# Attention PSUM reallocation: three ring banks, one head-accumulator bank, and the ACT evacuation moved ahead of the exponentials

A Trainium2 kernel in raw Bass, reviewed for correctness before it was run.

## The reference

~~~python
import numpy as np
import jax
import jax.numpy as jnp
def _softmax(x, axis=-1):
    return jax.nn.softmax(x, axis=axis)
def _gelu(x):
    return jax.nn.gelu(x, approximate=True)
def _silu(x):
    return jax.nn.silu(x)
def _sigmoid(x):
    return jax.nn.sigmoid(x)
def _layernorm(x, axis=-1, eps=1e-05):
    m = jnp.mean(x, axis=axis, keepdims=True)
    v = jnp.var(x, axis=axis, keepdims=True)
    return (x - m) / jnp.sqrt(v + eps)
def _scatter_add(tgt, idx, src, axis=0):
    return tgt.at[idx].add(src)
def _segment_sum(src, seg, n):
    return jax.ops.segment_sum(src, seg, n)
kernel_name = 'mk_macaron_d2_jaxref_r8_ce9458'
def setup_inputs(seed: int=0):
    np.random.seed(seed)
    _w = jnp.asarray
    def _L0_attn_setup():
        import jax, jax.numpy as jnp
        import numpy as np
        import math
        D_MODEL = 512
        NUM_HEADS = 32
        NUM_KV_HEADS = 8
        HEAD_DIM = D_MODEL // NUM_HEADS
        GROUP = NUM_HEADS // NUM_KV_HEADS
        SEQ_LEN = 256
        BATCH = 2
        ROPE_THETA = 10000.0
        def apply_rope(x, start_pos=0):
            b, h, s, hd = x.shape
            inv_freq = 1.0 / ROPE_THETA ** (jnp.arange(0, hd, 2, dtype=jnp.float32) / hd)
            pos = jnp.arange(start_pos, start_pos + s, dtype=jnp.float32)
            ang = pos[:, None] * inv_freq[None, :]
            cos = jnp.cos(ang).astype(x.dtype)
            sin = jnp.sin(ang).astype(x.dtype)
            xr = x[..., 0::2]
            xi = x[..., 1::2]
            out_r = xr * cos - xi * sin
            out_i = xr * sin + xi * cos
            return jnp.stack([out_r, out_i], axis=-1).reshape(b, h, s, hd)
        key = jax.random.key(seed)
        ks = jax.random.split(key, 5)
        qkv_dim = HEAD_DIM * (NUM_HEADS + 2 * NUM_KV_HEADS)
        scale = 1.0 / math.sqrt(D_MODEL)
        return {'x': jax.random.normal(ks[0], (BATCH, SEQ_LEN, D_MODEL), jnp.float32), 'w_qkv': jax.random.normal(ks[1], (qkv_dim, D_MODEL), jnp.float32) * scale, 'b_qkv': jax.random.normal(ks[2], (qkv_dim,), jnp.float32) * 0.01, 'w_o': jax.random.normal(ks[3], (D_MODEL, D_MODEL), jnp.float32) * scale, 'b_o': jax.random.normal(ks[4], (D_MODEL,), jnp.float32) * 0.01}
    _L0_attn_in = _L0_attn_setup()
    def _L0_ffn_setup():
        import jax, jax.numpy as jnp
        import numpy as np
        B, S, DIN, DOUT, R = (2, 256, 512, 512, 32)
        key = jax.random.key(seed)
        k1, k2, k3, k4, k5 = jax.random.split(key, 5)
        std = 1.0 / np.sqrt(R)
        return {'x': jax.random.normal(k1, (B, S, DIN), dtype=jnp.float32), 'W': jax.random.normal(k2, (DOUT, DIN), dtype=jnp.float32) * 0.02, 'lora_A': jax.random.normal(k3, (R, DIN), dtype=jnp.float32) * std, 'lora_B': jax.random.normal(k4, (DOUT, R), dtype=jnp.float32) * 0.01, 'magnitude': jax.random.uniform(k5, (DOUT,), dtype=jnp.float32) + 0.5}
    _L0_ffn_in = _L0_ffn_setup()
    def _L1_attn_setup():
        import jax, jax.numpy as jnp
        import numpy as np
        B, S, HIDDEN = (2, 256, 512)
        TP = 2
        PART = HIDDEN // TP
        NUM_HEADS = 16 // TP
        HEAD_DIM = PART // NUM_HEADS
        MASKED_BIAS = -10000.0
        key = jax.random.key(seed)
        k_x, k_wq, k_bq, k_wo, k_bo = jax.random.split(key, 5)
        x = jax.random.normal(k_x, (B, S, HIDDEN), dtype=jnp.float32)
        w_qkv = jax.random.normal(k_wq, (3 * PART, HIDDEN), dtype=jnp.float32) * 0.02
        b_qkv = jax.random.normal(k_bq, (3 * PART,), dtype=jnp.float32) * 0.02
        w_o = jax.random.normal(k_wo, (HIDDEN, PART), dtype=jnp.float32) * 0.02
        b_o = jax.random.normal(k_bo, (HIDDEN,), dtype=jnp.float32) * 0.02
        return {'x': x, 'w_qkv': w_qkv, 'b_qkv': b_qkv, 'w_o': w_o, 'b_o': b_o}
    _L1_attn_in = _L1_attn_setup()
    def _L1_ffn_setup():
        import jax, jax.numpy as jnp
        import numpy as np
        B, S, D, O, E, R = (2, 512, 512, 512, 8, 16)
        TOP_K = 2
        SCALING = 32.0 / 16.0
        key = jax.random.key(seed)
        k = jax.random.split(key, 6)
        x = jax.random.normal(k[0], (B, S, D), dtype=jnp.float32)
        W_base = jax.random.normal(k[1], (O, D), dtype=jnp.float32) * 0.02
        b_base = jax.random.normal(k[2], (O,), dtype=jnp.float32) * 0.02
        W_router = jax.random.normal(k[3], (E, D), dtype=jnp.float32) * 0.01
        lora_A = jax.random.normal(k[4], (E, R, D), dtype=jnp.float32) * (1.0 / np.sqrt(D))
        lora_B = jax.random.normal(k[5], (E, O, R), dtype=jnp.float32) * 0.02
        return {'x': x, 'W_base': W_base, 'b_base': b_base, 'W_router': W_router, 'lora_A': lora_A, 'lora_B': lora_B}
    _L1_ffn_in = _L1_ffn_setup()
    _d = {'L0_attn_x': _L0_attn_in['x'], 'L0_attn_w_qkv': _L0_attn_in['w_qkv'], 'L0_attn_b_qkv': _L0_attn_in['b_qkv'], 'L0_attn_w_o': _L0_attn_in['w_o'], 'L0_attn_b_o': _L0_attn_in['b_o'], 'L0_ffn_W': _L0_ffn_in['W'], 'L0_ffn_lora_A': _L0_ffn_in['lora_A'], 'L0_ffn_lora_B': _L0_ffn_in['lora_B'], 'L0_ffn_magnitude': _L0_ffn_in['magnitude'], 'L1_attn_w_qkv': _L1_attn_in['w_qkv'], 'L1_attn_b_qkv': _L1_attn_in['b_qkv'], 'L1_attn_w_o': _L1_attn_in['w_o'], 'L1_attn_b_o': _L1_attn_in['b_o'], 'L1_ffn_W_base': _L1_ffn_in['W_base'], 'L1_ffn_b_base': _L1_ffn_in['b_base'], 'L1_ffn_W_router': _L1_ffn_in['W_router'], 'L1_ffn_lora_A': _L1_ffn_in['lora_A'], 'L1_ffn_lora_B': _L1_ffn_in['lora_B']}
    _x0 = _d['L0_attn_x']
    _d['L0_attn_x'] = jax.random.normal(jax.random.fold_in(jax.random.key(seed), 1), (2, 1024, 512), dtype=_x0.dtype)
    del _x0
    return _d
def reference(L0_attn_x, L0_attn_w_qkv, L0_attn_b_qkv, L0_attn_w_o, L0_attn_b_o, L0_ffn_W, L0_ffn_lora_A, L0_ffn_lora_B, L0_ffn_magnitude, L1_attn_w_qkv, L1_attn_b_qkv, L1_attn_w_o, L1_attn_b_o, L1_ffn_W_base, L1_ffn_b_base, L1_ffn_W_router, L1_ffn_lora_A, L1_ffn_lora_B):
    def _L0_attn_ref(x, w_qkv, b_qkv, w_o, b_o):
        import jax, jax.numpy as jnp
        import numpy as np
        import math
        D_MODEL = 512
        NUM_HEADS = 32
        NUM_KV_HEADS = 8
        HEAD_DIM = D_MODEL // NUM_HEADS
        GROUP = NUM_HEADS // NUM_KV_HEADS
        SEQ_LEN = 256
        BATCH = 2
        ROPE_THETA = 10000.0
        def apply_rope(x, start_pos=0):
            b, h, s, hd = x.shape
            inv_freq = 1.0 / ROPE_THETA ** (jnp.arange(0, hd, 2, dtype=jnp.float32) / hd)
            pos = jnp.arange(start_pos, start_pos + s, dtype=jnp.float32)
            ang = pos[:, None] * inv_freq[None, :]
            cos = jnp.cos(ang).astype(x.dtype)
            sin = jnp.sin(ang).astype(x.dtype)
            xr = x[..., 0::2]
            xi = x[..., 1::2]
            out_r = xr * cos - xi * sin
            out_i = xr * sin + xi * cos
            return jnp.stack([out_r, out_i], axis=-1).reshape(b, h, s, hd)
        bs, seq_len, d_model = x.shape
        qkv = x @ w_qkv.T + b_qkv
        q_dim = NUM_HEADS * HEAD_DIM
        kv_dim = NUM_KV_HEADS * HEAD_DIM
        q, k, v = jnp.split(qkv, [q_dim, q_dim + kv_dim], axis=-1)
        q = q.reshape(bs, seq_len, NUM_HEADS, HEAD_DIM).transpose(0, 2, 1, 3)
        k = k.reshape(bs, seq_len, NUM_KV_HEADS, HEAD_DIM).transpose(0, 2, 1, 3)
        v = v.reshape(bs, seq_len, NUM_KV_HEADS, HEAD_DIM).transpose(0, 2, 1, 3)
        q = apply_rope(q, 0)
        k = apply_rope(k, 0)
        k = jnp.repeat(k, GROUP, axis=1)
        v = jnp.repeat(v, GROUP, axis=1)
        scores = jnp.einsum('bhqd,bhkd->bhqk', q, k) / math.sqrt(HEAD_DIM)
        causal = jnp.tril(jnp.ones((seq_len, seq_len), dtype=bool))
        scores = jnp.where(causal[None, None, :, :], scores, jnp.float32(-1e+20))
        attn = jax.nn.softmax(scores, axis=-1)
        out = jnp.einsum('bhqk,bhkd->bhqd', attn, v)
        out = out.transpose(0, 2, 1, 3).reshape(bs, seq_len, d_model)
        return out @ w_o.T + b_o
    def _L0_ffn_ref(x, W, lora_A, lora_B, magnitude):
        import jax, jax.numpy as jnp
        import numpy as np
        B, S, DIN, DOUT, R = (2, 256, 512, 512, 32)
        base = jnp.einsum('bsi,oi->bso', x, W)
        lora = jnp.einsum('bsr,or->bso', jnp.einsum('bsi,ri->bsr', x, lora_A), lora_B)
        eff_W = W + lora_B @ lora_A
        column_norm = jax.lax.stop_gradient(jnp.sqrt(jnp.sum(eff_W * eff_W, axis=1)))
        result = (base + lora) / column_norm[None, None, :]
        return result * magnitude[None, None, :]
    def _L1_attn_ref(x, w_qkv, b_qkv, w_o, b_o):
        import jax, jax.numpy as jnp
        import numpy as np
        B, S, HIDDEN = (2, 256, 512)
        TP = 2
        PART = HIDDEN // TP
        NUM_HEADS = 16 // TP
        HEAD_DIM = PART // NUM_HEADS
        MASKED_BIAS = -10000.0
        b, s, _ = x.shape
        qkv = x @ w_qkv.T + b_qkv
        q, k, v = jnp.split(qkv, 3, axis=-1)
        def to_heads(a):
            return a.reshape(b, s, NUM_HEADS, HEAD_DIM).transpose(0, 2, 1, 3)
        q, k, v = (to_heads(q), to_heads(k), to_heads(v))
        scores = jnp.einsum('bhfc,bhtc->bhft', k, q)
        causal = jnp.triu(jnp.ones((s, s), dtype=bool))
        scores = jnp.where(causal[None, None], scores, MASKED_BIAS)
        attn = jax.nn.softmax(scores, axis=-2)
        vals = jnp.einsum('bhft,bhfc->bhtc', attn, v)
        vals = vals.transpose(0, 2, 1, 3).reshape(b, s, PART)
        out = vals @ w_o.T + b_o
        return out
    def _L1_ffn_ref(x, W_base, b_base, W_router, lora_A, lora_B):
        import jax, jax.numpy as jnp
        import numpy as np
        B, S, D, O, E, R = (2, 512, 512, 512, 8, 16)
        TOP_K = 2
        SCALING = 32.0 / 16.0
        d = x.shape[-1]
        n_experts = W_router.shape[0]
        xf = x.reshape(-1, d)
        logits = xf @ W_router.T
        probs = jax.nn.softmax(logits, axis=-1)
        topk_p, topk_i = jax.lax.top_k(probs, TOP_K)
        topk_p = topk_p / jnp.sum(topk_p, axis=-1, keepdims=True)
        w = jnp.sum(jax.nn.one_hot(topk_i, n_experts, dtype=xf.dtype) * topk_p[..., None], axis=1)
        h = jnp.einsum('td,erd->ter', xf, lora_A)
        lora_out = jnp.einsum('ter,eor,te->to', h, lora_B, w) * SCALING
        base = x @ W_base.T + b_base
        return base + lora_out.reshape(x.shape[:-1] + (W_base.shape[0],))
    x = L0_attn_x
    x = x + 0.5 * _L0_ffn_ref(_layernorm(x, axis=-1), L0_ffn_W, L0_ffn_lora_A, L0_ffn_lora_B, L0_ffn_magnitude)
    x = x + _L0_attn_ref(_layernorm(x, axis=-1), L0_attn_w_qkv, L0_attn_b_qkv, L0_attn_w_o, L0_attn_b_o)
    x = x + 0.5 * _L0_ffn_ref(_layernorm(x, axis=-1), L0_ffn_W, L0_ffn_lora_A, L0_ffn_lora_B, L0_ffn_magnitude)
    x = x + 0.5 * _L1_ffn_ref(_layernorm(x, axis=-1), L1_ffn_W_base, L1_ffn_b_base, L1_ffn_W_router, L1_ffn_lora_A, L1_ffn_lora_B)
    x = x + _L1_attn_ref(_layernorm(x, axis=-1), L1_attn_w_qkv, L1_attn_b_qkv, L1_attn_w_o, L1_attn_b_o)
    x = x + 0.5 * _L1_ffn_ref(_layernorm(x, axis=-1), L1_ffn_W_base, L1_ffn_b_base, L1_ffn_W_router, L1_ffn_lora_A, L1_ffn_lora_B)
    return x
_drawn_inputs = setup_inputs
def setup_inputs(seed=0):
    import zlib
    import numpy as np
    out = dict(_drawn_inputs(seed))
    spreads = {}
    factors = {'L0_attn_b_qkv': 6.431,
     'L0_attn_b_o': 7.253,
     'L1_attn_w_qkv': 3.148,
     'L1_attn_b_qkv': 8.0,
     'L1_attn_b_o': 4.889,
     'L1_ffn_b_base': 5.083}
    for name, (base, spread) in spreads.items():
        noise = np.random.default_rng([zlib.crc32(name.encode()), seed]).standard_normal(out[name].shape)
        drawn = base * np.exp(spread * noise) if base else spread * noise
        out[name] = jnp.asarray(drawn.astype(out[name].dtype))
    for name, factor in factors.items():
        out[name] = (out[name] * factor).astype(out[name].dtype)
    return out
~~~

## The kernel before

This version passed the check below.

Parts that the change does not touch are left out, as marked.

~~~python
from contextlib import ExitStack
import numpy as np
import concourse.bass as bass
from concourse import mybir
F32 = mybir.dt.float32
F32R = mybir.dt.float32r
BF16 = mybir.dt.bfloat16
U32 = mybir.dt.uint32
ALU = mybir.AluOpType
ACT = mybir.ActivationFunctionType
AX = mybir.AxisListType
P = 128
BATCH, SEQ, D = 2, 1024, 512
NT = SEQ // P
KC = D // P
HALF = 512
EPS = 1e-5
EXPERTS, RANK = 8, 16
ER = EXPERTS * RANK
NEG = -1e30
AHEAD = 1.2
class Attention:
    def __init__(self, name, q_heads, kv_heads, dim, scale, unit_heads, rope):
        self.name, self.dim, self.scale, self.rope = name, dim, scale, rope
        self.unit_heads = unit_heads
# ... lines 26 to 51 left out
        self.plan_ring()
    def loads(self, rows):
        nq, nk = self.unit_heads, self.k_copies
        out = []
# ... lines 56 to 58 left out
    def feature_order(self):
        def blocks(first, heads):
            f = first + np.arange(heads * self.units * self.dim).reshape(self.units, heads, self.dim)
            return f.transpose(1, 0, 2).reshape(-1)
        return np.concatenate([blocks(0, self.unit_heads), blocks(self.q_feats, self.k_copies),
                               np.arange(self.qk_feats, self.feats)])
    def plan_ring(self):
# ... lines 66 to 73 left out
        done, due_m = 0, []
        def push(dst, upto):
            nonlocal done
            while done < min(upto, len(chunks)):
# ... lines 78 to 108 left out
LN_RANK = {FFN_A: 0, QKV0: 1, FFN_B: 2, MOE_A: 3, QKV1: 4, MOE_B: 5}
UPD_RANK = {FFN_A: 0, WO0: 1, FFN_B: 2, MOE_A: 3, WO1: 4, MOE_B: 5}
BIAS_RANK = {WO0: 0, MOE_A: 1, WO1: 2, MOE_B: 3}
MOE_RANK = {MOE_A: 0, MOE_B: 1}
CHAINS = [[FFN_A, QKV0], [WO0, FFN_B, MOE_A, QKV1], [WO1, MOE_B]]
ATT = {QKV0: A0, QKV1: A1}
WO_ATT = {WO0: A0, WO1: A1}
class Signal:
    def __init__(self, nc, ctx, name, per_seq):
        self.sem = ctx.enter_context(nc.semaphore(name))
# ... lines 119 to 121 left out
def build(nc, x_in, rope_cos, rope_sin, W, scratch, out):
    ctx = ExitStack()
    with ctx:
        def sb(name, shape, dt=F32):
            return ctx.enter_context(nc.sbuf_tensor(name, shape, dt))
# ... lines 127 to 199 left out
        def q_and_k(a, operands):
            return operands[:, 0:a.unit_heads, :], operands[:, a.unit_heads:, :]
        def values(a):
            w = a.dim + 1
            return v_mem[:, 0:NT * 8 * w].rearrange("p (t h w) -> p t h w", t=NT, h=8)
        def qkT(a):
            return qkT_mem[:, 0:a.blocks * 3 * SEQ].rearrange("p (r n s) -> p r n s", r=3, n=a.blocks)
        def qkT_flat(a):
            return qkT_mem[:, 0:a.blocks * 3 * SEQ].rearrange("p (n s) -> p n s", s=SEQ)
        bank = ctx.enter_context(nc.psum_tensor("bank", [P, 8, 512], F32))
        turn = [bank[:, 0, :], bank[:, 1, :]]
        prod = [bank[:, 2:4, :], bank[:, 4:6, :]]
        prod_flat = [p.rearrange("p n c -> p (n c)") for p in prod]
        partT = bank[:, 6:8, :].bitcast(BF16).rearrange("p n (b c) -> p (n b) c", c=P)
        scores = bank[:, 0:4, :]
        ring = [bank[:, 4, :], bank[:, 5, :]]
        heads = [bank[:, 6, :], bank[:, 7, :]]
        s_const = signal("const_ready", 0)
        s_pool = signal("pool_memsets", 0)
        gate_sum = signal("gate_sum", 2 * NT)
        staged = {n: ctx.enter_context(nc.semaphore(f"staged_{n}")) for n in ("wqkv0", "wo0", "base", "wqkv1", "wo1")}
        s_early = ctx.enter_context(nc.semaphore("tables_loaded"))
        s_w = ctx.enter_context(nc.semaphore("biases_loaded"))
        s_scratch = ctx.enter_context(nc.semaphore("dora_weight_stored"))
        s_ffn_in = ctx.enter_context(nc.semaphore("ffn_inputs_loaded"))
        s_eff = {n: ctx.enter_context(nc.semaphore(f"eff_{n}")) for n in
                 ("ab", "sum", "sq", "norm", "sqrt", "inv", "scale", "ready", "half_bias", "router_parts")}
        w_loaded = [signal(f"w_loaded{i}", 16 * 4) for i in range(2)]
        bqkv_loaded = signal("bqkv_loaded", 32)
        chunks_of = [2 if st == WO1 else KC for st in range(8)]
        w_hi_ready = signal("w_hi_ready", sum(chunks_of))
        w_ready = signal("w_ready", sum(chunks_of))
# ... lines 232 to 292 left out
        def _(sp):
# ... lines 294 to 309 left out
            def load_late():
                for dst, src in ((bx[WO0], W["bo0"]), (bx[WO1], W["bo1"]), (bx[MOE_A], W["bbase"])):
                    sp.dma_start(dst[:, :], src.partition_broadcast(P)).then_inc(s_w, 16)
                sp.dma_start(wlora[:, :], W["lora_b"]).then_inc(s_w, 16)
            def load_weights(b, st):
# ... lines 315 to 323 left out
            def chain(b, layers):
                for st in layers:
                    if st < MOE_B:
                        load_weights(b, st + 1)
                    elif b + 1 < BATCH:
                        load_weights(b + 1, FFN_A)
            def load_parts(a, dst, loads, u, sem):
                src = qkT(a)
                f = u * a.dim
                for i, part, first, n in loads:
                    sp.dma_start(dst[a.dim * i:a.dim * (i + 1), first:first + n, :],
                                 src[f:f + a.dim, part - 1, first:first + n, :]).then_inc(sem, 16)
            def load_operands(b, st, u):
                a, s = ATT[st], qs[st]
                if u >= 3:
                    sp.wait_ge(s["pv"].sem, s["pv"].at(b, (u - 2) * len(a.steps)))
                load_parts(a, aug_main(a, u), a.main_loads, u, s["main"][u % 3].sem)
            def load_rest(b, st, u):
                a, s = ATT[st], qs[st]
                if u >= 2:
                    sp.wait_ge(s["pv"].sem, s["pv"].at(b, (u - 1) * len(a.steps)))
                load_parts(a, aug_rest(u), a.rest_loads, u, s["rest"][u % 2].sem)
            def load_shift(b, st, u):
# ... lines 347 to 380 left out
                if b == 0:
                    load_late()
                attention(b, QKV0)
                chain(b, CHAINS[1])
                attention(b, QKV1)
                chain(b, CHAINS[2])
                store_x(b)
                if b + 1 < BATCH:
                    load_x(b + 1)
            for t in range(NT):
                sp.wait_ge(x_stored[t].sem, x_stored[t].at(BATCH, 0))
        @block.tensor
        def _(pe):
            mm = nc.tensor.matmul
            pe.wait_ge(s_ffn_in, 64)
            pe.wait_ge(s_const.sem, 8)
            for k in range(KC):
                mm(bank[:, k, :], dora_a[:, k * P:(k + 1) * P], dora_b, start=True, stop=True
                   ).then_inc(s_eff["ab"], 1)
            for k in range(KC):
                pe.wait_ge(s_eff["sq"], k + 1)
                last = mm(bank[:, 4, :], ones, probs[:, k, 0, :], start=(k == 0), stop=(k == KC - 1))
            last.then_inc(s_eff["norm"], 1)
            def turn_x(b, st, t):
                n = st * NT + t
                if st in WO_ATT:
                    if t == 0:
                        normed(QKV0 if st == WO0 else QKV1, b, pe)
                    src = features[:, t * D:(t + 1) * D]
                    kc = KC if st == WO0 else 2
                else:
                    pe.wait_ge(xn_ready.sem, xn_ready.at(b, LN_RANK[st] * NT + t + 1))
                    src, kc = xn[n % 2], KC
                wait(pe, xT_ready, b, n - 1)
                for k in range(kc):
                    last = nc.tensor.transpose(turn[n % 2][:, k * P:(k + 1) * P], src[:, k * P:(k + 1) * P], identf[:])
                last.then_inc(turned.sem, 1)
            def begin(b, st, t):
                n = st * NT + t
                pe.wait_ge(xT_ready.sem, xT_ready.at(b, n + 1))
                if n >= 2:
                    st2, t2 = divmod(n - 2, NT)
                    read, m = (qs[st2]["qkv"], t2 + 1) if st2 in ATT else (x_new, UPD_RANK[st2] * NT + t2 + 1)
                    wait(pe, read, b, m)
                else:
                    wait(pe, x_new, b, n - 1)
                return n
            def three_passes(dst, n, hi, lo, lora=False):
                x_hi, x_lo = xT[:, n % 2, 0, :, :], xT[:, n % 2, 1, :, :]
                kc = hi.shape[1]
# ... lines 431 to 435 left out
            def product(b, st, t):
# ... lines 437 to 439 left out
                if t == 0:
                    pe.wait_ge(w_ready.sem, w_ready.at(b, chunks_before(st + 1)))
                hi, lo = weights(st, w_hi), weights(st, w_lo)
                for c in range(2 if st in ATT else 1):
# ... lines 444 to 446 left out
                if st not in MOE_RANK:
                    last.then_inc(prod_ready.sem, 1)
            def router(b, st, t):
                n = begin(b, st, t)
                three_passes(prod[n % 2][:, 1, 0:ER + EXPERTS], n, whl[:, 0, :, :], whl[:, 1, :, :]
                             ).then_inc(hl_ready.sem, 1)
            def turn_hw(b, st, t):
                n, r = st * NT + t, MOE_RANK[st] * NT + t
                pe.wait_ge(hw_ready.sem, hw_ready.at(b, r + 1))
                nc.tensor.transpose(prod[n % 2][:, 1, 256:256 + P], hw[r % 2], identf[:]).then_inc(hw_turned.sem, 1)
            def lora(b, st, t):
                n, r = st * NT + t, MOE_RANK[st] * NT + t
                pe.wait_ge(hwT_ready.sem, hwT_ready.at(b, r + 1))
                mm(prod[n % 2][:, 0, :], hwT[r % 2], wlora[:, :], start=False, stop=True).then_inc(prod_ready.sem, 1)
            def turn_parts(b, st, t):
                a, s = ATT[st], qs[st]
                pe.wait_ge(s["p3"].sem, s["p3"].at(b, t + 1))
                if t > 0:
                    pe.wait_ge(s["evA"].sem, s["evA"].at(b, t))
                for m in range(3):
                    for f in range(a.blocks):
                        last = nc.tensor.transpose(partT[:, m * a.blocks + f, :], parts[t % 3][:, m, f * P:(f + 1) * P],
                                                   identb[:])
                last.then_inc(s["partT"].sem, 1)
            def chain(b, its):
                for i in range(len(its) + 6):
                    if i < len(its):
                        turn_x(b, *its[i])
                    if 2 <= i < len(its) + 2 and its[i - 2][0] in MOE_RANK:
                        turn_hw(b, *its[i - 2])
                    if 1 <= i < len(its) + 1 and its[i - 1][0] in MOE_RANK:
                        router(b, *its[i - 1])
                    if 2 <= i < len(its) + 2 and its[i - 2][0] in MOE_RANK:
                        lora(b, *its[i - 2])
                    if 1 <= i < len(its) + 1:
                        product(b, *its[i - 1])
                    if 5 <= i < len(its) + 5 and its[i - 5][0] in ATT:
                        turn_parts(b, *its[i - 5])
            def attention(b, st):
                a, s = ATT[st], qs[st]
                ns = len(a.steps)
                v = values(a)
                count = {"ring": 0, "diag": 0}
                def ring_item(kind, u, n):
                    i = count["ring"]
                    count["ring"] += 1
                    dst = ring[i % 2]
                    q, k = q_and_k(a, aug_main(a, u))
                    if i >= 2:
                        s_free(i)
                    if kind == "max":
                        t, kp, w, h0, nh = a.max_chunks[n]
                        if n == 0:
                            m = s["main"][u % 3]
                            pe.wait_ge(m.sem, m.at(b, 16 * a.main_dmas * (u // 3 + 1)))
                        diag = kp == 1 or t < 4
                        for h in range(nh):
                            last = mm(dst[:, h * w:(h + 1) * w], q[0:96, h0 + h, t * P:(t + 1) * P],
                                      k[0:96, (h0 + h) % a.k_copies, kp * HALF:kp * HALF + w],
                                      start=True, stop=not diag)
                            if diag:
                                last = mm(dst[:, (h + 1) * w - P:(h + 1) * w], identb[:], causal[:],
                                          start=False, stop=True)
                    elif kind == "shift":
                        m = 2 * a.unit_heads * NT
                        pe.wait_ge(s["shift"].sem, s["shift"].at(b, u + 1))
                        last = nc.tensor.transpose(dst[0:m, 0:P // 2].bitcast(BF16), shifts[:, u % 2, 0:m], identb[:])
                    else:
                        c = 2 * u + n
                        pe.wait_ge(s["raw"].sem, s["raw"].at(b, c + 1))
                        for j in range(4):
                            last = nc.tensor.transpose(dst[:, j * P:(j + 1) * P],
                                                       heads_raw[:, c % 2, j * P:(j + 1) * P], identf[:])
                    last.then_inc(s["ring_full"].sem, 1)
                def s_free(i):
                    kind, u, n = a.ring[i - 2]
                    read, m = {"max": (s["max_done"], u * len(a.max_chunks) + n + 1), "shift": (s["shiftT"], u + 1),
                               "norm": (s["normed"], 2 * u + n + 1)}[kind]
                    pe.wait_ge(read.sem, read.at(b, m))
                def score(g, first, last_):
                    u, k_ = divmod(g, ns)
                    c, j, q0, w = a.steps[k_]
                    q, k = q_and_k(a, aug_main(a, u))
                    if k_ == 0 and first == 0:
                        sr = s["shift_rows"][u % 2]
                        pe.wait_ge(sr.sem, sr.at(b, 32 * (u // 2 + 1)))
                        if a.rest_parts:
                            m = s["rest"][u % 2]
                            pe.wait_ge(m.sem, m.at(b, 16 * a.rest_dmas * (u // 2 + 1)))
                    for h in range(first, last_):
                        e = g * a.pairs + h // 2
                        if e >= 2 and h % 2 == 0:
                            pe.wait_ge(s["exp"].sem, s["exp"].at(b, e - 1))
                        dst = scores[:, 2 * (e % 2) + h % 2, 0:w]
                        last = mm(dst, k[0:98, h % a.k_copies, j * P:(j + 1) * P], q[0:98, h, q0:q0 + w],
                                  start=True, stop=not a.rest_parts)
                        if a.rest_parts:
                            q2, k2 = q_and_k(a, aug_rest(u))
                            last = mm(dst, k2[0:96, h, j * P:(j + 1) * P], q2[0:96, h, q0:q0 + w],
                                      start=False, stop=True)
                        if h % 2 == 1:
                            last.then_inc(s["scored"].sem, 1)
                def value(g):
                    u, k_ = divmod(g, ns)
                    c, j, q0, w = a.steps[k_]
                    ch = 2 * u + c
                    e = g * a.pairs
                    if j >= 4 * c:
                        count["diag"] += a.pairs
                        pe.wait_ge(s["masked"].sem, s["masked"].at(b, count["diag"]))
                    pe.wait_ge(s["exp"].sem, s["exp"].at(b, e + a.pairs))
                    if j == 0 and ch >= 2:
                        pe.wait_ge(s["raw"].sem, s["raw"].at(b, ch - 1))
                    for h in range(a.unit_heads):
                        kv = u if a.grouped else u * a.unit_heads + h
                        last = mm(heads[ch % 2][a.rows * h:a.rows * h + a.dim + 1, q0 - HALF * c:HALF],
                                  v[:, j, kv, :], probs[:, (e + h // 2) % 6, h % 2, 0:w],
                                  start=(j == 0), stop=(j == 4 * c + 3))
                    last.then_inc(s["pv"].sem, 1)
                pe.wait_ge(s["ones"].sem, s["ones"].at(b, 1))
                pe.wait_ge(s["v_ones"].sem, s["v_ones"].at(b, 1))
                pe.wait_ge(s["v"].sem, s["v"].at(b, NT))
                for it in a.ring_first:
                    ring_item(*it)
                for g in range(a.units * ns + a.lag + 4):
                    half = a.unit_heads // 2
                    if g < a.units * ns:
                        score(g, 0, half)
                    for it in a.ring_at[g][0]:
                        ring_item(*it)
                    if g < a.units * ns:
                        score(g, half, a.unit_heads)
                    for it in a.ring_at[g][1]:
                        ring_item(*it)
                    if a.lag <= g < a.units * ns + a.lag:
                        value(g - a.lag)
                    for it in a.ring_at[g][2]:
                        ring_item(*it)
            for b in range(BATCH):
                chain(b, items[0])
                attention(b, QKV0)
                pe.wait_ge(s_w, 16 * 4)
                pe.wait_ge(s_eff["router_parts"], 2)
                chain(b, items[1])
                attention(b, QKV1)
                chain(b, items[2])
        @block.vector
        def _(dve):
            V = nc.vector
            V.memset(minus_half[:], -0.5).then_inc(s_const.sem, 1)
            V.memset(ones, 1.0).then_inc(s_const.sem, 1)
            V.memset(heads[0], 0.0).then_inc(s_const.sem, 1)
            V.memset(heads[1], 0.0).then_inc(s_const.sem, 1)
            dve.wait_ge(s_ffn_in, 64)
            for k in range(KC):
                dve.wait_ge(s_eff["ab"], k + 1)
                V.tensor_tensor(eff[:, k, :], bank[:, k, :], eff[:, k, :], ALU.add).then_inc(s_eff["sum"], 1)
            for k in range(KC):
                dve.wait_ge(s_eff["sum"], k + 1)
                V.tensor_tensor(probs[:, k, 0, :], eff[:, k, :], eff[:, k, :], ALU.mult).then_inc(s_eff["sq"], 1)
            dve.wait_ge(s_eff["sqrt"], 1)
            V.reciprocal(probs[:, 5, 0, :], probs[:, 4, 0, :]).then_inc(s_eff["inv"], 1)
            dve.wait_ge(s_eff["inv"], 1)
            V.scalar_tensor_tensor(probs[:, 5, 1, :], probs[:, 5, 0, :], 0.5, magnitude, ALU.mult, ALU.mult
                                   ).then_inc(s_eff["scale"], 1)
            dve.wait_ge(s_eff["scale"], 1)
            for k in range(KC):
                V.tensor_tensor(eff[:, k, :], eff[:, k, :], probs[:, 5, 1, :], ALU.mult).then_inc(s_eff["ready"], 1)
# ... lines 615 to 725 left out
            def chain(b, its):
# ... lines 727 to 729 left out
                for i in range(len(its) + 4):
# ... lines 731 to 734 left out
                    if i < len(its):
                        turned_lo(b, *its[i])
                    if 3 <= i < len(its) + 3 and its[i - 3][0] in ATT:
                        rope_sum(b, *its[i - 3])
                    if 2 <= i < len(its) + 2:
                        epilogue(b, *its[i - 2])
                        if its[i - 2][0] in ATT:
                            rope_cos_part(b, *its[i - 2])
                    if 1 <= i < len(its) + 1 and its[i - 1][0] in MOE_RANK:
                        routing(b, *its[i - 1])
                        weigh(b, *its[i - 1])
                    if 3 <= i < len(its) + 3 and its[i - 3][0] in ATT:
                        rest1(b, *its[i - 3])
            def attention(b, st):
                a, s = ATT[st], qs[st]
                for i, (kind, u, n) in enumerate(a.ring):
                    src = ring[i % 2]
                    dve.wait_ge(s["ring_full"].sem, s["ring_full"].at(b, i + 1))
                    if kind == "max":
                        t, kp, w, h0, nh = a.max_chunks[n]
                        V.tensor_reduce(maxes[:, u % 2, kp, h0:h0 + nh, t],
                                        src[:, 0:nh * w].rearrange("p (h w) -> p h w", h=nh), AX.X, ALU.max
                                        ).then_inc(s["max_done"].sem, 1)
                        if n == len(a.max_chunks) - 1:
                            shift_parts(b, st, u)
                    elif kind == "shift":
                        m = 2 * a.unit_heads * NT
                        if u >= 2:
                            sr = s["shift_rows"][u % 2]
                            dve.wait_ge(sr.sem, sr.at(b, 32 * (u // 2)))
                        V.tensor_copy(shiftT[0:m, u % 2, :], src[0:m, 0:P // 2].bitcast(BF16)
                                      ).then_inc(s["shiftT"].sem, 1)
                    else:
                        c = 2 * u + n
                        nh, d = a.unit_heads, a.dim
                        blocks = src.rearrange("p (g r) -> p g r", r=a.rows)
                        wait(dve, s["normed"], b, c)
                        V.reciprocal(inv_sum[:, 0:4 * nh].unsqueeze(2), blocks[:, :, d:d + 1]).then_inc(s["inv"].sem, 1)
                        dve.wait_ge(s["inv"].sem, s["inv"].at(b, c + 1))
                        width = a.q_feats
                        dst = features[:, :].rearrange("p (t f) -> p t f", f=D)[
                            :, 4 * n:4 * n + 4, u * nh * d:(u + 1) * nh * d].rearrange("p t (h d) -> p t h d", h=nh)
                        V.tensor_tensor(dst, src.rearrange("p (t h r) -> p t h r", t=4, h=nh)[:, :, :, 0:d],
# ... lines 778 to 803 left out
        def _(act):
            A = nc.scalar
            act.wait_ge(s_eff["norm"], 1)
            A.activation(probs[:, 4, 0, :], bank[:, 4, :], ACT.Sqrt).then_inc(s_eff["sqrt"], 1)
            for k in range(KC):
                act.wait_ge(s_eff["ready"], k + 1)
                A.copy(weights(FFN_A, w_hi)[:, k, :], eff[:, k, :]).then_inc(w_hi_ready.sem, 1)
            def copy_turned(b, st, t):
                n = st * NT + t
                kc = chunks_of[st]
                act.wait_ge(turned.sem, turned.at(b, n + 1))
                A.copy(xT[:, n % 2, 0, 0:kc, :], turn[n % 2][:, 0:kc * P].rearrange("p (k c) -> p k c", k=kc)
                       ).then_inc(xT_hi_ready.sem, 1)
            def split_chunk(b, st, k):
                if k == 0:
                    ld = w_loaded[st % 2]
                    act.wait_ge(ld.sem, ld.at(b, 16 * (st // 2 + (st % 2))))
                A.copy(weights(st, w_hi)[:, k, :], weights(st, w_lo)[:, k, :].bitcast(F32)).then_inc(w_hi_ready.sem, 1)
            def gate_exp(b, st, t):
                r = MOE_RANK[st] * NT + t
                act.wait_ge(route_step.sem, route_step.at(b, 9 * r + 2))
                A.activation(route[:, 1:2], route[:, 0:1], ACT.Exp).then_inc(route_exp.sem, 1)
            def copy_hw(b, st, t):
                n, r = st * NT + t, MOE_RANK[st] * NT + t
                act.wait_ge(hw_turned.sem, hw_turned.at(b, r + 1))
                A.copy(hwT[r % 2], prod[n % 2][:, 1, 256:256 + P]).then_inc(hwT_ready.sem, 1)
            def part1(b, st, t):
                a, s = ATT[st], qs[st]
                act.wait_ge(s["roped"].sem if a.rope else s["qkv"].sem, s["qkv"].at(b, t + 1))
                if t >= 3:
                    act.wait_ge(s["partT"].sem, s["partT"].at(b, t - 2))
                src = rot[t % 2] if a.rope else qkv[t % 3]
                A.copy(parts[t % 3][:, 0, 0:a.qk_feats], src[:, 0:a.qk_feats]).then_inc(s["p1"].sem, 1)
            def part2(b, st, t):
                a, s = ATT[st], qs[st]
                act.wait_ge(s["r1"].sem, s["r1"].at(b, t + 1))
                A.copy(parts[t % 3][:, 1, 0:a.qk_feats], rest[t % 2][:, 0:a.qk_feats]).then_inc(s["p2"].sem, 1)
            def evacuate(b, st, t):
                a, s = ATT[st], qs[st]
                act.wait_ge(s["partT"].sem, s["partT"].at(b, t + 1))
                A.copy(qkT_flat(a)[:, :, t * P:(t + 1) * P], partT[:, 0:3 * a.blocks, :]).then_inc(s["evA"].sem, 1)
            def chain(b, its):
                for i in range(len(its) + 7):
                    if i < len(its):
                        copy_turned(b, *its[i])
                        st, t = its[i]
                        nb, nst = (b, st + 1) if st < MOE_B else (b + 1, FFN_A)
                        if nb < BATCH and 2 <= t < 2 + chunks_of[nst]:
                            split_chunk(nb, nst, t - 2)
                    if 2 <= i < len(its) + 2 and its[i - 2][0] in MOE_RANK:
                        copy_hw(b, *its[i - 2])
                    if 6 <= i < len(its) + 6 and its[i - 6][0] in ATT:
                        evacuate(b, *its[i - 6])
                    if 1 <= i < len(its) + 1 and its[i - 1][0] in MOE_RANK:
                        gate_exp(b, *its[i - 1])
                    if 3 <= i < len(its) + 3 and its[i - 3][0] in ATT:
                        part1(b, *its[i - 3])
                    if 4 <= i < len(its) + 4 and its[i - 4][0] in ATT:
                        part2(b, *its[i - 4])
            def attention(b, st):
                a, s = ATT[st], qs[st]
                ns = len(a.steps)
                for g in range(a.units * ns + a.lag + 2):
                    if g < a.units * ns:
                        c, j, q0, w = a.steps[g % ns]
                        for pr in range(a.pairs):
                            e = g * a.pairs + pr
                            act.wait_ge(s["scored"].sem, s["scored"].at(b, e + 1))
                            if e >= 6:
                                act.wait_ge(s["pv"].sem, s["pv"].at(b, (e - 6) // a.pairs + 1))
                            A.activation(probs[:, e % 6, :, 0:w], scores[:, 2 * (e % 2):2 * (e % 2) + 2, 0:w], ACT.Exp,
                                         scale=a.scale).then_inc(s["exp"].sem, 1)
                    for c in range(2):
                        e = g - a.lag - 1 - a.last_step[c]
                        if e >= 0 and e % ns == 0 and e // ns < a.units:
                            ch = 2 * (e // ns) + c
                            act.wait_ge(s["pv"].sem, s["pv"].at(b, e + a.last_step[c] + 1))
                            if ch >= 2:
                                act.wait_ge(s["ring_full"].sem, s["ring_full"].at(b, a.norm_at[ch - 2] + 1))
                            A.copy(heads_raw[:, ch % 2, :], heads[ch % 2]).then_inc(s["raw"].sem, 1)
            for b in range(BATCH):
                chain(b, items[0])
                attention(b, QKV0)
                chain(b, items[1])
                attention(b, QKV1)
                chain(b, items[2])
        @block.gpsimd
        def _(pool):
            G = nc.gpsimd
            def mask_tile(tile, fill_first, op, fill, i):
                G.memset(tile[:, :], fill_first).then_inc(s_pool.sem, 1)
                pool.wait_ge(s_pool.sem, i)
                return G.affine_select(out=tile[:, :], in_=tile[:, :], compare_op=op, fill=fill, base=0,
                                       pattern=[[-1, P]], channel_multiplier=1)
            mask_tile(identf, 0.0, ALU.not_equal, 1.0, 1).then_inc(s_const.sem, 1)
            mask_tile(identb, 0.0, ALU.not_equal, 1.0, 2).then_inc(s_const.sem, 1)
            mask_tile(causal, 0.0, ALU.is_ge, NEG, 3).then_inc(s_const.sem, 1)
            G.iota(expert_no[:], pattern=[[1, EXPERTS]], base=0, channel_multiplier=0,
                   allow_small_or_imprecise_dtypes=True).then_inc(s_const.sem, 1)
            pool.wait_ge(s_const.sem, 8)
            def split_chunk(b, st, k):
                n = chunks_before(st) + k + 1
                hi, lo = weights(st, w_hi)[:, k, :], weights(st, w_lo)[:, k, :]
                pool.wait_ge(w_hi_ready.sem, w_hi_ready.at(b, n))
                G.tensor_tensor(lo, lo.bitcast(F32), hi.bitcast(F32), ALU.subtract).then_inc(w_ready.sem, 1)
            def rstd_of(b, st, t):
                if st not in LN_RANK:
                    return
                n = LN_RANK[st] * NT + t
                pool.wait_ge(ln_mv.sem, ln_mv.at(b, n + 1))
                G.tensor_scalar(var_eps[:, n % 3, :], mv[:, n % 3, 1:2], EPS, None, ALU.add).then_inc(ln_eps.sem, 1)
                pool.wait_ge(ln_eps.sem, ln_eps.at(b, n + 1))
                G.tensor_tensor(rstd[:, n % 3, :], var_eps[:, n % 3, :], minus_half[:, :], ALU.pow
                                ).then_inc(ln_rstd.sem, 1)
            def bias_x(b, st, t):
                if st not in BIAS_RANK:
                    return
                if st in LN_RANK:
                    pool.wait_ge(xn_ready.sem, xn_ready.at(b, LN_RANK[st] * NT + t + 1))
                else:
                    pool.wait_ge(x_new.sem, x_new.at(b, (UPD_RANK[st] - 1) * NT + t + 1))
                G.tensor_tensor(x[:, t, :], x[:, t, :], bx[st][:, :], ALU.add).then_inc(x_biased.sem, 1)
            def rope(b, st, t):
# ... lines 927 to 929 left out
                n = a.qk_feats // 16
                pool.wait_ge(s["qkv"].sem, s["qkv"].at(b, t + 1))
                src = qkv[t % 3][:, 0:a.qk_feats]
                if t >= 1:
                    pool.wait_ge(s["roped"].sem, s["roped"].at(b, t))
                for im in range(2):
                    o = rs.rearrange("p (h d c) -> p h d c", d=8, c=2)[:, :, :, im]
                    i_ = src.rearrange("p (h d c) -> p h d c", d=8, c=2)[:, :, :, 1 - im]
                    sn = sin2[:, t, :].rearrange("p (d c) -> p d c", c=2)[:, :, im].unsqueeze(1).to_broadcast([P, n, 8])
                    last = G.tensor_tensor(o, i_, sn, ALU.mult)
                last.then_inc(s["sin"].sem, 1)
            def copy_v(b, st, t):
                a, s = ATT[st], qs[st]
                pool.wait_ge(s["qkv"].sem, s["qkv"].at(b, t + 1))
                v = values(a)
                if t == 0:
                    G.memset(v[:, :, :, a.dim:a.dim + 1], 1.0).then_inc(s["v_ones"].sem, 1)
                G.tensor_copy(v[:, t, :, 0:a.dim],
                              qkv[t % 3][:, a.qk_feats:a.feats].rearrange("p (h d) -> p h d", h=8)
                              ).then_inc(s["v"].sem, 1)
            def part3(b, st, t):
                a, s = ATT[st], qs[st]
                pool.wait_ge(s["p2"].sem, s["p2"].at(b, t + 1))
                G.tensor_tensor(parts[t % 3][:, 2, 0:a.qk_feats], rest[t % 2][:, 0:a.qk_feats],
                                parts[t % 3][:, 1, 0:a.qk_feats], ALU.subtract).then_inc(s["p3"].sem, 1)
# ... lines 955 to 972 left out
            def attention(b, st):
                a, s = ATT[st], qs[st]
                pool.wait_ge(s["partT"].sem, s["partT"].at(b, NT))
                for u in range(3):
                    _, k = q_and_k(a, aug_main(a, u))
                    last = G.memset(k[96:98, :, :], 1.0)
                last.then_inc(s["ones"].sem, 1)
                for g in range(a.units * len(a.steps)):
                    c, j, q0, w = a.steps[g % len(a.steps)]
                    if j < 4 * c:
                        continue
                    for pr in range(a.pairs):
                        e = g * a.pairs + pr
                        pool.wait_ge(s["exp"].sem, s["exp"].at(b, e + 1))
                        p = probs[:, e % 6, :, 0:P]
                        G.affine_select(out=p, in_=p, compare_op=ALU.is_ge, fill=0.0, base=0,
                                        pattern=[[0, 2], [1, P]], channel_multiplier=-1
                                        ).then_inc(s["masked"].sem, 1)
            for b in range(BATCH):
                chain(b, items[0])
                attention(b, QKV0)
                if b == 0:
                    pool.wait_ge(s_w, 16 * 4)
                    pool.wait_ge(s_eff["half_bias"], 1)
                chain(b, items[1])
                attention(b, QKV1)
                chain(b, items[2])
_INS = ["L0_attn_x", "L0_attn_w_qkv", "L0_attn_b_qkv", "L0_attn_w_o", "L0_attn_b_o", "L0_ffn_W", "L0_ffn_lora_A",
        "L0_ffn_lora_B", "L0_ffn_magnitude", "L1_attn_w_qkv", "L1_attn_b_qkv", "L1_attn_w_o", "L1_attn_b_o",
        "L1_ffn_W_base", "L1_ffn_b_base", "L1_ffn_W_router", "L1_ffn_lora_A", "L1_ffn_lora_B"]
def kernel(**inputs):
# ... lines 1004 to 1026 left out
    w = {n[:-5]: nc.dram_tensor(n, v.shape, F32, kind="ExternalInput").ap() for n, v in arrays.items()}
    scratch = {n: nc.dram_tensor(f"staging_{n}", w[n].shape if n in w else (D, D), F32, kind="Internal").ap()
               for n in ("wqkv0", "wo0", "base", "wqkv1", "wo1", "dora")}
    out = nc.dram_tensor("out_dram", (BATCH, SEQ, D), F32, kind="ExternalOutput").ap()
# ... lines 1031 to 1034 left out
~~~

## The change

The PE-to-DVE ring used for the max, shift and norm items grows from two PSUM banks to three, so the tensor engine can run one item further ahead of the vector engine. The bank comes from the head accumulators, which shrink from two banks to one. Each new query chunk therefore waits until the previous chunk has been copied to `heads_raw`. ACT now makes that copy before the exponentials of the same step, to keep the new wait short.

~~~diff
--- before.py
+++ after.py
@@ -211,10 +211,10 @@
         prod = [bank[:, 2:4, :], bank[:, 4:6, :]]
         prod_flat = [p.rearrange("p n c -> p (n c)") for p in prod]
         partT = bank[:, 6:8, :].bitcast(BF16).rearrange("p n (b c) -> p (n b) c", c=P)
         scores = bank[:, 0:4, :]
-        ring = [bank[:, 4, :], bank[:, 5, :]]
-        heads = [bank[:, 6, :], bank[:, 7, :]]
+        ring = [bank[:, 4, :], bank[:, 5, :], bank[:, 7, :]]
+        heads = bank[:, 6, :]
         s_const = signal("const_ready", 0)
         s_pool = signal("pool_memsets", 0)
         gate_sum = signal("gate_sum", 2 * NT)
         staged = {n: ctx.enter_context(nc.semaphore(f"staged_{n}")) for n in ("wqkv0", "wo0", "base", "wqkv1", "wo1")}
@@ -392,9 +392,9 @@
         @block.tensor
         def _(pe):
             mm = nc.tensor.matmul
             pe.wait_ge(s_ffn_in, 64)
-            pe.wait_ge(s_const.sem, 8)
+            pe.wait_ge(s_const.sem, 7)
             for k in range(KC):
                 mm(bank[:, k, :], dora_a[:, k * P:(k + 1) * P], dora_b, start=True, stop=True
                    ).then_inc(s_eff["ab"], 1)
             for k in range(KC):
@@ -489,11 +489,11 @@
                 count = {"ring": 0, "diag": 0}
                 def ring_item(kind, u, n):
                     i = count["ring"]
                     count["ring"] += 1
-                    dst = ring[i % 2]
+                    dst = ring[i % 3]
                     q, k = q_and_k(a, aug_main(a, u))
-                    if i >= 2:
+                    if i >= 3:
                         s_free(i)
                     if kind == "max":
                         t, kp, w, h0, nh = a.max_chunks[n]
                         if n == 0:
@@ -518,9 +518,9 @@
                             last = nc.tensor.transpose(dst[:, j * P:(j + 1) * P],
                                                        heads_raw[:, c % 2, j * P:(j + 1) * P], identf[:])
                     last.then_inc(s["ring_full"].sem, 1)
                 def s_free(i):
-                    kind, u, n = a.ring[i - 2]
+                    kind, u, n = a.ring[i - 3]
                     read, m = {"max": (s["max_done"], u * len(a.max_chunks) + n + 1), "shift": (s["shiftT"], u + 1),
                                "norm": (s["normed"], 2 * u + n + 1)}[kind]
                     pe.wait_ge(read.sem, read.at(b, m))
                 def score(g, first, last_):
@@ -554,13 +554,13 @@
                     if j >= 4 * c:
                         count["diag"] += a.pairs
                         pe.wait_ge(s["masked"].sem, s["masked"].at(b, count["diag"]))
                     pe.wait_ge(s["exp"].sem, s["exp"].at(b, e + a.pairs))
-                    if j == 0 and ch >= 2:
-                        pe.wait_ge(s["raw"].sem, s["raw"].at(b, ch - 1))
+                    if j == 0 and ch >= 1:
+                        pe.wait_ge(s["raw"].sem, s["raw"].at(b, ch))
                     for h in range(a.unit_heads):
                         kv = u if a.grouped else u * a.unit_heads + h
-                        last = mm(heads[ch % 2][a.rows * h:a.rows * h + a.dim + 1, q0 - HALF * c:HALF],
+                        last = mm(heads[a.rows * h:a.rows * h + a.dim + 1, q0 - HALF * c:HALF],
                                   v[:, j, kv, :], probs[:, (e + h // 2) % 6, h % 2, 0:w],
                                   start=(j == 0), stop=(j == 4 * c + 3))
                     last.then_inc(s["pv"].sem, 1)
                 pe.wait_ge(s["ones"].sem, s["ones"].at(b, 1))
@@ -594,10 +594,9 @@
         def _(dve):
             V = nc.vector
             V.memset(minus_half[:], -0.5).then_inc(s_const.sem, 1)
             V.memset(ones, 1.0).then_inc(s_const.sem, 1)
-            V.memset(heads[0], 0.0).then_inc(s_const.sem, 1)
-            V.memset(heads[1], 0.0).then_inc(s_const.sem, 1)
+            V.memset(heads, 0.0).then_inc(s_const.sem, 1)
             dve.wait_ge(s_ffn_in, 64)
             for k in range(KC):
                 dve.wait_ge(s_eff["ab"], k + 1)
                 V.tensor_tensor(eff[:, k, :], bank[:, k, :], eff[:, k, :], ALU.add).then_inc(s_eff["sum"], 1)
@@ -747,9 +746,9 @@
                         rest1(b, *its[i - 3])
             def attention(b, st):
                 a, s = ATT[st], qs[st]
                 for i, (kind, u, n) in enumerate(a.ring):
-                    src = ring[i % 2]
+                    src = ring[i % 3]
                     dve.wait_ge(s["ring_full"].sem, s["ring_full"].at(b, i + 1))
                     if kind == "max":
                         t, kp, w, h0, nh = a.max_chunks[n]
                         V.tensor_reduce(maxes[:, u % 2, kp, h0:h0 + nh, t],
@@ -863,8 +862,16 @@
             def attention(b, st):
                 a, s = ATT[st], qs[st]
                 ns = len(a.steps)
                 for g in range(a.units * ns + a.lag + 2):
+                    for c in range(2):
+                        e = g - a.lag - 1 - a.last_step[c]
+                        if e >= 0 and e % ns == 0 and e // ns < a.units:
+                            ch = 2 * (e // ns) + c
+                            act.wait_ge(s["pv"].sem, s["pv"].at(b, e + a.last_step[c] + 1))
+                            if ch >= 2:
+                                act.wait_ge(s["ring_full"].sem, s["ring_full"].at(b, a.norm_at[ch - 2] + 1))
+                            A.copy(heads_raw[:, ch % 2, :], heads).then_inc(s["raw"].sem, 1)
                     if g < a.units * ns:
                         c, j, q0, w = a.steps[g % ns]
                         for pr in range(a.pairs):
                             e = g * a.pairs + pr
@@ -872,16 +879,8 @@
                             if e >= 6:
                                 act.wait_ge(s["pv"].sem, s["pv"].at(b, (e - 6) // a.pairs + 1))
                             A.activation(probs[:, e % 6, :, 0:w], scores[:, 2 * (e % 2):2 * (e % 2) + 2, 0:w], ACT.Exp,
                                          scale=a.scale).then_inc(s["exp"].sem, 1)
-                    for c in range(2):
-                        e = g - a.lag - 1 - a.last_step[c]
-                        if e >= 0 and e % ns == 0 and e // ns < a.units:
-                            ch = 2 * (e // ns) + c
-                            act.wait_ge(s["pv"].sem, s["pv"].at(b, e + a.last_step[c] + 1))
-                            if ch >= 2:
-                                act.wait_ge(s["ring_full"].sem, s["ring_full"].at(b, a.norm_at[ch - 2] + 1))
-                            A.copy(heads_raw[:, ch % 2, :], heads[ch % 2]).then_inc(s["raw"].sem, 1)
             for b in range(BATCH):
                 chain(b, items[0])
                 attention(b, QKV0)
                 chain(b, items[1])
@@ -899,9 +898,9 @@
             mask_tile(identb, 0.0, ALU.not_equal, 1.0, 2).then_inc(s_const.sem, 1)
             mask_tile(causal, 0.0, ALU.is_ge, NEG, 3).then_inc(s_const.sem, 1)
             G.iota(expert_no[:], pattern=[[1, EXPERTS]], base=0, channel_multiplier=0,
                    allow_small_or_imprecise_dtypes=True).then_inc(s_const.sem, 1)
-            pool.wait_ge(s_const.sem, 8)
+            pool.wait_ge(s_const.sem, 7)
             def split_chunk(b, st, k):
                 n = chunks_before(st) + k + 1
                 hi, lo = weights(st, w_hi)[:, k, :], weights(st, w_lo)[:, k, :]
                 pool.wait_ge(w_hi_ready.sem, w_hi_ready.at(b, n))
~~~

## The check

The check is the build for the chip, then a run in the instruction-level simulator with its race detector on. The run must end, and the outputs must be finite and agree with the reference within bounds. The ways it can end:

A. it passes
B. a data race: two accesses to the same memory (SBUF, PSUM or DRAM) that nothing orders, a PSUM bank conflict among them
C. a semaphore race: a wait that different increments can meet, or an increment or clear that is not ordered with a wait and can change what the wait sees
D. deadlock or hang: instructions wait on each other for ever, whether the build finds the cycle, the simulator stops, or the run times out
E. NaN or inf turns up in an output or on the way
F. wrong values: finite, but they differ from the reference by more than the check allows
G. a read of memory that was never written or still holds another tile's data, or an access out of bounds
H. the build refuses the kernel: no space, an operand or instruction that the hardware rules do not allow, or a check of the builder such as low-precision accumulation
I. the chip stops the program with an error

## The review, before the run

**Heads, bank 6 (least trusted).** PE accumulates a chunk, ACT copies it, and the next chunk overwrites it. ACT waits for `pv` at `e + a.last_step[c] + 1`, so the chunk is complete. PE waits `if j == 0 and ch >= 1` for `raw` at `ch`, which means copies 0 to ch-1 are done. That is the right count for one buffer. `start=(j == 0)` covers all 512 columns, so nothing old is accumulated.

This relies on `a.steps` finishing chunk 0 before chunk 1 begins. The list is not shown. An interleaved order would hang at the first `j == 0` of chunk 1. `last_step` and the `raw` order fit the sequential reading, with 4 + 8 = 12 steps.

**Cycle between ACT and PE.** Let L be the last step of a chunk.
- The copy sits at ACT iteration L+lag+1 and needs value(L), which PE issues in iteration L+lag after score(L+lag). With two pairs that score needs exponentials only through step L+lag-1.
- Value(L+1), in PE iteration L+lag+1, needs the copy. The score before it needs exponentials through L+lag, which precede the copy in ACT order.
- With six `probs` slots and two pairs, the exponentials of step G need values through G-3. At lag 3, step L+4 needs value(L+1), which needs the copy. The old order would deadlock there; the moved block closes it.
- With one pair, step G needs values through G-6, which is looser.
- The copy of `ch` also waits for `ring_full` at `norm_at[ch - 2] + 1`. That norm belongs to a chunk one unit (12 steps) earlier. PE's loop ends at `a.units * ns + a.lag + 4`, which suggests norms are placed within a few steps. The item therefore precedes the blocked value.
- The final copy falls at g = units*ns + lag, inside ACT's range.

**Ring, banks 4, 5, 7.** PE and DVE both use `i % 3`. `s_free` looks at `a.ring[i - 3]` and starts at `i >= 3`. Its three counts (max, shift, norm) are cumulative and in ring order. DVE reads only columns that the item wrote, so bank 7 needs no memset.

**Bank 7 against partT.** Items 0 to 2 have no ring wait, and item 2 now lands where `evacuate` read. PE's first max item waits on `main`. Those DMAs read `qkT` over the whole sequence, so they must follow every evacuation; the SP wait itself is hidden. In the other direction, the next `turn_parts` follows `turn_x` of WO, which calls `normed(...)`. The last ring items are norms, so DVE has finished with bank 7.

**Constants.** DVE now increments `s_const` 3 times and Pool 4 times. Both visible waits say 7. A leftover wait for 8 in omitted code would hang, but the routing that uses `expert_no` is already ordered behind Pool's `rstd`.

**Uninitialised rows.** The head copy reads all 128 partitions, including rows no value matmul writes. Bank 6 is memset and then fully covered by eight partT blocks (15 or 12 blocks in all). Paired finite bf16 words are finite as fp32, and the norm ignores those columns.

**Other reuse.** `heads_raw` is still guarded by the norm's `ring_full`. `shifts` stays safe because DVE handles shift u-2 before `shift_parts` of u. `aug_main` is guarded by `pv`, and PE order is unchanged.

**Bank conflicts.** The Trainium skill's PSUM page says two engines may not access one bank and quadrant at once. Each ring item has its own bank until it is released, and bank 6 alternates under `pv` and `raw`.

**Build and numerics.** `heads` is a 2-D view, sliced as `heads[c]` was. Output partitions, widths and dtypes are unchanged, as is the arithmetic.

Chances: A 86%, B 4%, C 1%, D 5%, E 1%, F 1%, G 1%, H 1%, I 0%.

Forecast: A

## The result

The version passed the check.

## Which parts matter

Each of these was run through the same check:

- the change without its part at lines 598 to 599 (from `V.memset(heads[0], 0.0).then_inc(s_const.sem, 1)`) of the kernel before: was refused by the build ("AssertionError: ap=AP(tensor=PSumTensorHandle(name='bank', shape=VecI64([128, 8, 512]), dtype=dt.float32, base_partition=0, manual_sbuf_range=None, manual_base_name=None, donated_from=None), offset=3072, ap=[[1, 512]], const_val=None, runtime_checks=(), dep_tracking_offset=None) /   line 1031, in kernel: build(nc, w.pop("x"), w.pop("rope_cos"), w.pop("rope_sin"), w, scratch, out) /   line 593, in build: @block.vector")
- the change without its part at lines 751 to 867 (from `src = ring[i % 2]`) of the kernel before: failed with a data race ("PsumBankConflict: PSUM bank conflict (core 0): DVE READ(bank) and the earlier PE WRITE(bank) both use PSUM bank 4, partitions 0-31, and nothing orders them: the earlier instruction is PE instruction #498 and engine DVE is only synchronized with PE instructions through #496. Two engines may not access one 2048-byte PSUM bank within the same 32-partition quadrant at the same time, reads included and whether or not their bytes overlap (here partitions 0-127 on PE and 0-127 on DVE): the bank is one single-ported RAM per partition and the hardware does not ar")
- the change without its part at lines 876 to 903 (from `for c in range(2):`) of the kernel before: was refused by the build ("AssertionError: tensor_copy partition size mismatch: AP[0] has 128 partitions, AP[1] has 512 partitions /   line 1038, in kernel: build(nc, w.pop("x"), w.pop("rope_cos"), w.pop("rope_sin"), w, scratch, out) /   line 802, in build: @block.scalar")

## Why

**One head bank.** PE accumulates a chunk in bank 6, ACT copies it to `heads_raw`, and PE then starts the next chunk in the same bank. ACT's copy waits for `pv` at `e + a.last_step[c] + 1`, so the last value step has finished. PE waits `if j == 0 and ch >= 1` for `raw` at `ch`, so copies 0 to ch-1 are done. Keeping the old count, `ch - 1`, would have let a `start=True` matmul into a bank ACT had not yet read (not run).

**The moved copy.** Call a chunk's last step L.
- In PE order, score(L+lag+1) comes before value(L+1). Value(L+1) waits for the copy.
- In ACT order, the exponentials of step L+lag now come just before the copy, and those of step L+lag+1 just after it.
- With two pairs, an exponential of step G waits for values through G-3, from `(e - 6) // a.pairs + 1`.
- The exponentials in front of the copy therefore need values no later than L+lag-3, which is at most L while lag is 3 or less. The old kernel needed the same bound: at lag 4, value(G-3) would stand behind score(G+1), which needs step G's exponentials.

Had the copy stayed behind the exponentials of step L+lag+1, those would need value(L+lag-2). At lag 3 that is value(L+1), which waits for the copy behind them: a cycle. The value of `lag` is not printed and this order was not run alone. The run that kept the old block, beside the moved one, was refused earlier, because `heads[ch % 2]` now indexes the partition dimension: "AP[0] has 128 partitions, AP[1] has 512 partitions".

**Three ring banks.** PE writes `ring[i % 3]`, DVE reads `ring[i % 3]`, and `s_free` looks back to `a.ring[i - 3]`. The two indices must move together; a look-back left at `i - 2` would wait for a later item than the bank's last one and lose the extra lead (not run). One run left out DVE's new index and also ACT's inserted copy block. It failed with a bank conflict on bank 4 between a DVE read and a PE write. The index explains this: DVE's item 2 would read bank 4, while PE put item 2 in bank 7 and may write item 3 into bank 4 once item 0 is released. The missing copies cannot put DVE on a wrong bank, though the run does not separate the two omissions.

**Bank 7 changing hands.** It holds part of `partT` during a chain and ring items during attention. Going in, the first max item waits on the `main` DMAs, which read what ACT's `evacuate` wrote. Going out, WO's `turn_x` calls `normed(...)`. The SP wait is not printed; the race detector found nothing on this path.

**Constants.** DVE now increments `s_const` three times and Pool four times, so both waits read 7. A wait left at 8 would never be met, since only seven increments exist (not run alone). Leaving out the memset hunk was refused by the build, with the one-dimensional pattern `ap=[[1, 512]]` that `heads[0]` now yields.

**Unwritten rows.** The copy reads all 128 partitions of bank 6, which the memset fills first. Bank 7 is no longer memset, and DVE reads there only columns its item wrote.

**Not settled.** The gain in time is not shown. No run isolates the `raw` count, `s_free` or the order of ACT's copy.

## On a chip

The pass shows neither how long the shared head bank makes PE wait nor whether the third ring bank pays for it; no timing is shown. Several heads accumulate in bank 6 at once, and the Trainium skill's PSUM page calls such groups independent on trn2 when they lie in different 32-partition quadrants. That rests on `a.rows`, whose value is not printed, though the norm's views make it 128 divided by `a.unit_heads`.

## The review in hindsight

The forecast was right. The deciding step was counting the new wait, "That is the right count for one buffer", together with placing the copy between two steps of exponentials in ACT order. The ring was also checked at all three places, and the run with DVE's part (and ACT's inserted copies) left out failed on a DVE read of a ring bank.

One link was thin. The review says the exponentials through L+lag "precede the copy in ACT order", and its next bullet gives what an exponential waits for, values through G-3, but applies that to step L+4 and not to these. If they needed value(L+1), the cycle would be back. The line `(e - 6) // a.pairs + 1` gives values through L+lag-3 for two pairs, safe for lag up to 3. The old kernel's own pass already implies that bound. The statement that the old order would deadlock holds for the lag of 3 the review names; no run shows it.

## What to carry to other kernels

When a ring changes depth, check the writer's index, the reader's index and the look-back of the release wait together; here a run without the reader's part (and without ACT's copies) ended in a PSUM bank conflict. When a list of buffers becomes one view, search for every remaining index into it: two runs with such an index left in were refused by the build, because it now selected partitions. When a double buffer becomes single, recount the reuse wait and place the copy in its engine's program order against everything the blocked engine needs first.
